# A change to a kernel

A Trainium2 kernel in raw Bass. Each change is traced through the code before it is run; then its result is given, and at the end why.

## The inputs

From the reference program:

~~~python
kernel_name = 'mk_flamingo_gated_d1_seqx_r2_1afa08'
~~~

The reference program's inputs, by name, type and shape:

~~~text
x: float32 [4, 2048, 512]
ctx_1024: float32 [4, 77, 512]
g_xattn: float32 [1]
g_ffn: float32 [1]
L0_xattn_ln_gamma: float32 [512]
L0_xattn_ln_beta: float32 [512]
L0_xattn_w_q: float32 [512, 1024]
L0_xattn_w_kv: float32 [512, 2048]
L0_xattn_w_out: float32 [1024, 512]
L0_xattn_b_out: float32 [512]
L0_xattn_gate: float32 [1]
L0_ffn_gate_w: float32 [10, 512]
L0_ffn_gate_b: float32 [10]
L0_ffn_expert_w: float32 [8, 512, 512]
L0_ffn_expert_b: float32 [8, 512]
~~~

## The kernel

This version passes the check below. Parts that the changes do not touch are left out, as marked.

~~~python
from contextlib import ExitStack
import concourse.bass as bass
from concourse import mybir
from concourse.alu_op_type import AluOpType as ALU
F32 = mybir.dt.float32
F16 = mybir.dt.float16
I32 = mybir.dt.int32
U32 = mybir.dt.uint32
ACT = mybir.ActivationFunctionType
AX_X = mybir.AxisListType.X
P = 128
D = 512
DT = D // P
HEADS = 16
DH = 64
INNER = HEADS * DH
PAIRS = INNER // P
BATCH = 4
SEQ = 2048
KEYS = 77
TOKENS = BATCH * SEQ
TILES = TOKENS // P
TPB = SEQ // P
COLS = HEADS * KEYS
KT = -(-COLS // P)
LAST = COLS - (KT - 1) * P
ROOM = P - LAST
LAST_LO = LAST + (LAST - ROOM)
BANK_HEADS = (6, 5, 5)
HEAD0 = (0, 6, 11)
PT_GROUPS = ((0, 4), (4, 8), (8, 10))
EPS = 1e-5
EXPERTS = 8
GATES = EXPERTS + 2
TOP_K = 2
SPARE_TILES = 16
CHOICE_TILES = EXPERTS * TILES + SPARE_TILES
REGION_ROWS = TILES * P
TABLE_TILES = TOP_K * CHOICE_TILES
TABLE_ROWS = TABLE_TILES * P
NO_ROW = float(1 << 25)
GROUP = 4
GROUPS = TILES // GROUP
RANK0 = 2 * GROUP * GATES
RING = 5
PASSES = -(-(TILES + EXPERTS) // RING)
LIST = PASSES * RING
NO_TOKEN = float(TOKENS)
M_SCALE = 64.0
U_SCALE = 64.0
P_SCALE = 4096.0
G_SCALE = 64.0
W_SCALE = 64.0
PRODUCTS = ((0, 0), (0, 1), (1, 0))
REGION = DT * 2 * COLS
REGIONS = BATCH + 1
W_STEP = COLS
def load_u(engine, u_sb, u_dram, b, g):
    u = u_dram[bass.ds(b, 1)].rearrange("a r l n -> (a r) l n")
    k0, k1 = PT_GROUPS[g]
    whole = min(k1, KT - 1)
    yield engine.dma_start(u_sb[:, k0:whole], u[k0 * P:whole * P].rearrange("(k p) l n -> p k l n", p=P))
    if k1 == KT:
        first = (KT - 1) * P
        yield engine.dma_start(u_sb[0:LAST, KT - 1], u[first:COLS, 0:1].broadcast_to([LAST, 2, D]))
        yield engine.dma_start(u_sb[LAST:P, KT - 1, 0], u[first:first + ROOM, 1])
        yield engine.dma_start(u_sb[LAST:LAST_LO, KT - 1, 1], u[first + ROOM:COLS, 1])
class Rows:
    def __init__(self, stack, nc):
        def sb(name, shape, dt=F32):
            return stack.enter_context(nc.sbuf_tensor(name, shape, dt))
        def sem(name):
            return stack.enter_context(nc.semaphore(name))
# ... lines 74 to 80 stand in the diff
        self.rstd = sb("rstd", [P, 2, 1])
        self.minus_half = sb("minus_half", [P, 1])
        self.z = sb("z", [P, 2, D])
        self.z_parts = sb("z_parts", [P, 2, 2, D], F16)
        self.zT = sb("zT", [P, 2, 2, DT, P], F16)
        self.gate_parts = sb("gate_parts", [P, DT, 2, GATES], F16)
        self.gates = sb("gates", [P, 3])
        self.tanhs = sb("tanhs", [P, 3])
        self.ffn_gain = sb("ffn_gain", [P, 1])
        self.affine_in = sem("affine_in")
        self.half_ready = sem("half_ready")
        self.x_ln_in = [sem(f"x_ln_in{s}") for s in range(2)]
        self.stats_ready = sem("stats_ready")
        self.moments_ready = sem("moments_ready")
        self.spread_ready = sem("spread_ready")
        self.rstd_ready = sem("rstd_ready")
        self.z_ready = sem("z_ready")
        self.affine_done = sem("affine_done")
        self.z_hi_ready = sem("z_hi_ready")
        self.z_lo_ready = sem("z_lo_ready")
        self.zT_in = [sem(f"zT_in{s}") for s in range(2)]
# ... lines 102 to 108 stand in the diff
    C_SCALE, W16, K_SCALE = 16.0, 64.0, 16.0
    KV_CHUNKS, WQ_CHUNKS, WOUT_CHUNKS = 4, 2, 2
    PER_CHUNK = PAIRS // WOUT_CHUNKS
    PAIR_KEYS = 2 * KEYS
    G0 = DT
    K0 = G0 + 1
    V0 = K0 + PAIRS
# ... lines 116 to 123 stand in the diff
        def sb(name, shape, dt=F32):
            return stack.enter_context(nc.sbuf_tensor(name, shape, dt))
        def sem(name):
            return stack.enter_context(nc.semaphore(name))
        CHUNK = 2 * DT * D
        k_parts = arena[:, 0:2 * PAIRS * CK].rearrange("p (l m c) -> p l m c", l=2, m=PAIRS)
        at = [2 * PAIRS * CK] + [REGION + n * CHUNK for n in range(KV_CHUNKS - 1 + WQ_CHUNKS)]
        raws = [arena[:, a:a + CHUNK].bitcast(F32).rearrange("p (t n) -> p t n", t=DT) for a in at]
        raw_kv, raw_wq = raws[:KV_CHUNKS], raws[KV_CHUNKS:]
        at = REGION + (KV_CHUNKS - 1 + WQ_CHUNKS) * CHUNK
        kvw_parts = arena[:, at:at + KV_CHUNKS * CHUNK].rearrange("p (c l t n) -> p c l t n", c=KV_CHUNKS, l=2, t=DT)
        at += KV_CHUNKS * CHUNK
        ctxT = arena[:, at:at + 2 * DT * CK].rearrange("p (l t c) -> p l t c", l=2, t=DT)
        lent = u_sb[:].rearrange("p k l n -> p (k l n)")
        ctx_sb = lent[0:KEYS, 0:2 * BATCH * D].bitcast(F32).rearrange("p (b d) -> p b d", b=BATCH)
        gate_rows = lent[0:GATES, 2 * BATCH * D:2 * (BATCH + 1) * D].bitcast(F32)
# ... lines 140 to 149 stand in the diff
        u_gain = sb("u_gain", [P, 1])
        banks = [stack.enter_context(nc.psum_tensor(f"fold{i}", [P, 512], F32)) for i in range(NB)]
        ctx_in = sem("ctx_in")
        kv_in = [sem(f"kv_in{i}") for i in range(KV_CHUNKS)]
        wq_in = [sem(f"wq_in{i}") for i in range(WQ_CHUNKS)]
        wout_in = [sem(f"wout_in{i}") for i in range(WOUT_CHUNKS)]
        small_in = sem("small_in")
        gate_rows_in = sem("gate_rows_in")
        tanh_ready = sem("tanh_ready")
        gain_ready = sem("gain_ready")
        ones_ready = sem("ones_ready")
        bias_hi_ready = sem("bias_hi_ready")
        bias_lo_ready = sem("bias_lo_ready")
        chunk_hi_ready = sem("chunk_hi_ready")
        chunk_lo_ready = sem("chunk_lo_ready")
        wout_scaled = sem("wout_scaled")
        wout_lo_ready = sem("wout_lo_ready")
        v_clear = sem("v_clear")
        product_ready = sem("product_ready")
        hi_ready = sem("hi_ready")
        lo_ready = sem("lo_ready")
        u_stored = row.u_stored
        fill_ready = sem("fill_ready")
        table_clear = sem("table_clear")
        def by_head(to, part, m, a):
            h = 2 * m + a
            return to[HALVES[a], part, :, h * KEYS:(h + 1) * KEYS]
        def u_job(n):
            b, k = divmod(n, KT)
            return b, k, P if k < KT - 1 else LAST
        def staged(n):
            b, k, _ = u_job(n)
            if b == 0:
                return 0 if k == KT - 1 else None
            return n - KT + 1
        def job(n):
            bank = banks[n % NB]
            if n == G0:
                return [(row.gate_parts[:, :, 0, :], row.gate_parts[:, :, 1, :], row.gate_parts[:, :, 0, :],
                         bank[:, 0:DT * GATES].rearrange("p (t g) -> p t g", t=DT), G_SCALE)]
            if n < K0:
                return [(ctxT[:, 0, n], ctxT[:, 1, n], ctxT[:, 0, n], bank[:, 0:CK], C_SCALE)]
            if n < V0:
                m = n - K0
                return [(k_parts[:, 0, m], k_parts[:, 1, m], k_parts[:, 0, m], bank[:, 0:CK], K_SCALE / (C_SCALE * W16))]
            if n < WQ0:
                m = n - V0
                return [(by_head(v_block, 0, m, a), by_head(v_block, 1, m, a), by_head(v_block, 0, m, a),
                         bank[HALVES[a], 0:CK].rearrange("p (b j) -> p b j", b=BATCH), K_SCALE / (C_SCALE * W16))
                        for a in range(2)]
# ... lines 200 to 213 stand in the diff
            b, k, rows = u_job(n)
            stage = u_stage[:, staged(n) % US]
            if b > 0:
                return [(stage[0:rows], u_dram[b, k * P:k * P + rows])]
            return [(stage[0:LAST, 0:1].broadcast_to([LAST, 2, D]), u_sb[0:LAST, k]),
                    (stage[0:ROOM, 1], u_sb[LAST:P, k, 0]),
                    (stage[ROOM:LAST, 1], u_sb[LAST:LAST_LO, k, 1])]
# ... lines 221 to 227 stand in the diff
        block = stack.enter_context(nc.Block())
        @block.sync
        def _(sp):
            def load_columns(to, src, c, signal):
                sp.dma_start(to, src[:, c * D:(c + 1) * D].rearrange("(t p) n -> p t n", p=P)).then_inc(signal, 16)
            sp.dma_start(ctx_sb[:], ctx.rearrange("b j d -> j b d")).then_inc(ctx_in, 16)
            sp.dma_start(gates[:, 0:1], gate.rearrange("(a b) -> a b", a=1).broadcast_to([P, 1])).then_inc(small_in, 16)
            sp.dma_start(gates[:, 1:2], g_xattn.rearrange("(a b) -> a b", a=1).broadcast_to([P, 1])).then_inc(small_in, 16)
            sp.dma_start(gates[:, 2:3], g_ffn.rearrange("(a b) -> a b", a=1).broadcast_to([P, 1])).then_inc(small_in, 16)
            sp.dma_start(bias[:], b_out.rearrange("(a d) -> a d", a=1)).then_inc(small_in, 16)
            sp.dma_start(gate_rows[:], gate_w).then_inc(gate_rows_in, 16)
            for c in range(KV_CHUNKS):
                load_columns(raw_kv[c], wkv, c, kv_in[c])
            for c in range(WQ_CHUNKS):
                load_columns(raw_wq[c], wq, c, wq_in[c])
            sp.wait_ge(product_ready, K0)
            for c in range(WOUT_CHUNKS):
                sp.dma_start(raw_wout[:, c * PER_CHUNK:(c + 1) * PER_CHUNK],
                             wout[c * PER_CHUNK * P:(c + 1) * PER_CHUNK * P, :].rearrange("(m p) n -> p m n", p=P)).then_inc(
                                 wout_in[c], 16)
            sp.wait_ge(fill_ready, 2)
            sp.dma_start(table.rearrange("(p c r) w -> p c (r w)", p=P, c=FILLS),
                         fill[:].rearrange("p r w -> p (r w)").unsqueeze(1).broadcast_to([P, FILLS, FILL * 4]),
                         ).then_inc(table_clear, 16)
            sp.dma_start(row.gamma[:], ln_gamma.rearrange("(a d) -> a d", a=1).broadcast_to([P, D])).then_inc(
                row.affine_in, 16)
            sp.dma_start(row.beta[:], ln_beta.rearrange("(a d) -> a d", a=1).broadcast_to([P, D])).then_inc(
                row.affine_in, 16)
            for i in range(2):
# ... lines 257 to 264 stand in the diff
                        sp.dma_start(row.x_ln[:, i, :], x_in[(i + 2) * P:(i + 3) * P, :]).then_inc(row.x_ln_in[i], 16)
                if n == TURNED:
                    sp.wait_ge(row.z_hi_ready, 1)
                    sp.wait_ge(row.z_lo_ready, 1)
                    sp.dma_start_transpose(out=row.zT[:, 0].rearrange("p l t q -> p (l t) q"),
                                           in_=row.z_parts[:, 0].rearrange("p l d -> p (l d)")).then_inc(row.zT_in[0], 16)
                if staged(n) is not None:
                    for piece, to in u_pieces(n):
                        sp.dma_start(to, piece).then_inc(u_stored[staged(n) % US], 16)
            sp.wait_ge(u_stored[0], u_stores(0, 0))
            sp.wait_ge(table_clear, 16)
        @block.tensor
        def _(pe):
            def bank(n):
                if n >= NB:
                    pe.wait_ge(hi_ready, n - NB + 1)
                    pe.wait_ge(lo_ready, n - NB + 1)
                return banks[n % NB]
            pe.wait_ge(ctx_in, 16)
            for t in range(DT):
                out = bank(t)
                for b in range(BATCH):
                    last = pe.transpose(out[:, b * KEYS:(b + 1) * KEYS], ctx_sb[:, b, t * P:(t + 1) * P],
                                        ident[0:KEYS, 0:KEYS])
                last.then_inc(product_ready, 1)
            out = bank(G0)
            pe.wait_ge(gate_rows_in, 16)
            for t in range(DT):
                last = pe.transpose(out[:, t * GATES:(t + 1) * GATES], gate_rows[:, t * P:(t + 1) * P],
                                    ident[0:GATES, 0:GATES])
            last.then_inc(product_ready, 1)
            pe.wait_ge(hi_ready, DT)
            pe.wait_ge(lo_ready, DT)
            for m in range(2 * PAIRS):
                out = bank(K0 + m)
                c, col = divmod(m * P, D)
                pe.wait_ge(chunk_hi_ready, c + 1)
                pe.wait_ge(chunk_lo_ready, c + 1)
                for t in range(DT):
                    for wp, cp in PRODUCTS:
                        last = pe.matmul(out[:, 0:CK], kvw_parts[:, c, wp, t, col:col + P], ctxT[:, cp, t, :],
                                         start=(t == 0 and (wp, cp) == PRODUCTS[0]),
                                         stop=(t == DT - 1 and (wp, cp) == PRODUCTS[-1]))
                last.then_inc(product_ready, 1)
            for m in range(PAIRS):
                out = bank(WQ0 + m)
                c, col = divmod(m * P, D)
                pe.wait_ge(wq_in[c], 16)
# ... lines 313 to 339 stand in the diff
                        last = pe.matmul(out[0:mine, :], v_block[:, vp, b, k * P:k * P + mine], wout_parts[:, m, wp, :],
                                         start=((vp, wp) == PRODUCTS[0]), stop=((vp, wp) == PRODUCTS[-1]))
                        if k == 0 and (vp, wp) == PRODUCTS[0]:
# ... lines 343 to 353 stand in the diff
            act.activation(tanhs[:], gates[:], ACT.Tanh).then_inc(tanh_ready, 1)
            act.mul(bias_parts[:, 0], bias[:], W16).then_inc(bias_hi_ready, 1)
            for what, n in ORDER:
                if what == "chunk" and n < KV_CHUNKS:
                    act.wait_ge(kv_in[n], 16)
                    act.mul(kvw_parts[:, n, 0], raw_kv[n], W16).then_inc(chunk_hi_ready, 1)
                    continue
                if what == "chunk":
                    c = n - KV_CHUNKS
                    pairs = slice(c * PER_CHUNK, (c + 1) * PER_CHUNK)
                    act.wait_ge(wout_in[c], 16)
                    act.mul(wout_parts[:, pairs, 0, :], raw_wout[:, pairs], W16).then_inc(chunk_hi_ready, 1)
# ... lines 366 to 374 stand in the diff
                stage_free(act, n)
                act.wait_ge(product_ready, n + 1)
                for hi, lo, hi_there, sums, scale in job(n):
                    last = act.activation(hi, sums, ACT.Copy, scale=scale)
                last.then_inc(hi_ready, 1)
        @block.vector
        def _(dve):
            def measure(i, s):
                dve.wait_ge(row.x_ln_in[s], 16 * (i // 2) + 16)
                dve.bn_stats(row.stats[:, s], row.x_ln[:, s, :]).then_inc(row.stats_ready, 1)
                dve.wait_ge(row.stats_ready, i + 1)
                dve.bn_aggr(row.moments[:, s], row.stats[:, s]).then_inc(row.moments_ready, 1)
                dve.wait_ge(row.moments_ready, i + 1)
                dve.tensor_scalar(row.spread[:, s], row.moments[:, s, 1:2], 1.0 + EPS, EPS * EPS, ALU.mult,
                                  ALU.add).then_inc(row.spread_ready, 1)
            dve.memset(ones_row[:], C_SCALE).then_inc(ones_ready, 1)
            dve.memset(row.minus_half[:], -0.5).then_inc(row.half_ready, 1)
            dve.wait_ge(tanh_ready, 1)
            dve.scalar_tensor_tensor(u_gain[:], tanhs[:, 0:1], U_SCALE / (K_SCALE * W16), tanhs[:, 1:2], ALU.mult,
                                     ALU.mult).then_inc(gain_ready, 1)
            dve.tensor_scalar(row.ffn_gain[:], tanhs[:, 2:3], 1.0 / W_SCALE, None, ALU.mult)
            dve.wait_ge(bias_hi_ready, 1)
            dve.scalar_tensor_tensor(bias_parts[:, 1], bias[:], W16, bias_parts[:, 0], ALU.mult,
                                     ALU.subtract).then_inc(bias_lo_ready, 1)
            for what, n in ORDER:
                if what == "chunk":
                    if n < KV_CHUNKS:
                        dve.wait_ge(chunk_hi_ready, n + 1)
                        dve.scalar_tensor_tensor(kvw_parts[:, n, 1].rearrange("p t n -> p (t n)"),
                                                 raw_kv[n].rearrange("p t n -> p (t n)"), W16,
# ... lines 405 to 416 stand in the diff
                                                 ALU.subtract, ALU.mult).then_inc(row.z_ready, 1)
                    for i in range(2):
                        dve.wait_ge(row.rstd_ready, i + 1)
# ... lines 420 to 426 stand in the diff
                    last = dve.scalar_tensor_tensor(lo, sums, scale, hi_there, ALU.mult, ALU.subtract)
                last.then_inc(lo_ready, 1)
        @block.gpsimd
        def _(pool):
            pool.memset(fill[:], 0.0).then_inc(fill_ready, 1)
            pool.wait_ge(fill_ready, 1)
            pool.memset(fill[:, :, 0:1], NO_TOKEN).then_inc(fill_ready, 1)
            pool.memset(v_block[:].rearrange("p l b c -> p (l b c)").bitcast(F32), 0.0).then_inc(v_clear, 1)
            for c in range(WOUT_CHUNKS):
                pairs = slice(c * PER_CHUNK, (c + 1) * PER_CHUNK)
                pool.wait_ge(chunk_hi_ready, KV_CHUNKS + c + 1)
                pool.tensor_scalar(raw_wout[:, pairs], raw_wout[:, pairs], W16, None, ALU.mult).then_inc(wout_scaled, 1)
                pool.wait_ge(wout_scaled, c + 1)
                pool.tensor_tensor(wout_parts[:, pairs, 1, :], raw_wout[:, pairs], wout_parts[:, pairs, 0, :],
                                   ALU.subtract).then_inc(wout_lo_ready, 1)
            pool.wait_ge(row.half_ready, 1)
            for i in range(2):
                pool.wait_ge(row.spread_ready, i + 1)
                pool.tensor_tensor(row.rstd[:, i], row.spread[:, i], row.minus_half[:], ALU.pow).then_inc(row.rstd_ready, 1)
            for i in range(2):
                pool.wait_ge(row.z_hi_ready, i + 1)
                pool.tensor_tensor(row.z_parts[:, i, 1, :], row.z[:, i, :], row.z_parts[:, i, 0, :],
                                   ALU.subtract).then_inc(row.z_lo_ready, 1)
            pool.wait_ge(row.spread_ready, 3)
            pool.tensor_tensor(row.rstd[:, 0], row.spread[:, 0], row.minus_half[:], ALU.pow).then_inc(row.rstd_ready, 1)
def attend(nc, ident, ident16, x_in, u_dram, m_all, u_sb, comb, gate_b,
           ln, table, placed, ones16, expert_w, w_parts, listing, expert_b, expert_bias, bias_in):
    with ExitStack() as stack:
        def sb(name, shape, dt=F32):
            return stack.enter_context(nc.sbuf_tensor(name, shape, dt))
        def psum(name, shape, dt=F32):
            return stack.enter_context(nc.psum_tensor(name, shape, dt))
        def sem(name):
            return stack.enter_context(nc.semaphore(name))
        w_raw = sb("w_raw", [P, 2, D // 2])
        gamma, beta, x_ln, z, z_parts, zT = ln.gamma, ln.beta, ln.x_ln, ln.z, ln.z_parts, ln.zT
        stats, moments, spread, rstd, minus_half = ln.stats, ln.moments, ln.spread, ln.rstd, ln.minus_half
        gate_parts, ffn_gain = ln.gate_parts, ln.ffn_gain
        x_res = sb("x_res", [P, 2, D])
        top = sb("top", [P, 2, HEADS])
        less = sb("less", [P, 2, HEADS])
        minus_scale = sb("minus_scale", [P, BANK_HEADS[0]])
        expd = sb("expd", [P, 2, COLS])
        total = sb("total", [P, 2, HEADS])
        inverse = sb("inverse", [P, 2, HEADS])
        p_parts = sb("p_parts", [P, 2, KT * P], F16)
        pT = sb("pT", [P, 2, 2, KT, P], F16)
        x_out = sb("x_out", [P, 2, D])
        x_stats = sb("x_stats", [P, 2, 6])
        x_moments = sb("x_moments", [P, GROUP, 2])
        x_spread = sb("x_spread", [P, 2, 1])
        y = sb("y", [P, 2, D])
        y_parts = sb("y_parts", [P, 2, 2, D], F16)
        yT = sb("yT", [P, 2, 2, DT, P], F16)
        gate_bias = sb("gate_bias", [P, GATES])
        logits_hi = sb("logits_hi", [P, GROUP, GATES])
        logits = sb("logits", [P, GROUP, GATES])
        largest = sb("largest", [P, GROUP, 8])
        found = sb("found", [P, GROUP, 8], U32)
        expert = sb("expert", [P, GROUP, TOP_K])
        no_second = sb("no_second", [P, GROUP])
        apart = sb("apart", [P, GROUP])
        moved = sb("moved", [P, GROUP])
        user = sb("user", [P, GROUP, TOP_K])
        kept_moved = sb("kept_moved", [P, GROUP])
        gap = sb("gap", [P, GROUP, TOP_K])
        ratio = sb("ratio", [P, GROUP, TOP_K])
        norms = sb("norms", [P, GROUP, 2])
        onehot = sb("onehot", [P, GROUP, TOP_K * EXPERTS], F16)
        hot_sum = sb("hot_sum", [P, TOP_K * EXPERTS])
        iota_e = sb("iota_e", [P, TOP_K, EXPERTS])
        region = sb("region", [P, TOP_K, EXPERTS])
        iota_t = sb("iota_t", [P, TILES])
        below = sb("below", [P, P], F16)
        place = sb("place", [P, GROUP, TOP_K * EXPERTS])
        mine = sb("mine", [P, GROUP * TOP_K, EXPERTS])
        row = sb("row", [P, GROUP * TOP_K])
        no_row = sb("no_row", [P, GROUP * TOP_K])
        row_f = sb("row_f", [P, GROUP * TOP_K])
        row_whole = sb("row_whole", [P, GROUP * TOP_K], I32)
# ... lines 507 to 513 left out
        scores = [[psum(f"scores{s}_{k}", [P, 512]) for k in range(3)] for s in range(2)]
# ... lines 515 to 595 left out
        def w_half(i, s, part):
            at = part * D + s * (D // 2)
            return w_parts[:, bass.ds(i // 2, 1), at:at + D // 2].rearrange("p a n -> p (a n)")
        def rows(tensor, i):
# ... lines 600 to 602 left out
        def _(sp):
            def load_x_ln(i, s):
                sp.dma_start(x_ln[:, s, :], rows(x_in, i)).then_inc(x_ln_in[s], 16)
            def load_x_res(i, s):
                sp.dma_start(x_res[:, s, :], rows(x_in, i)).then_inc(x_res_in[s], 16)
# ... lines 608 to 644 left out
            def store(i, s):
                sp.wait_ge(x_out_ready, i + 1)
                sp.dma_start(rows(comb, i).rearrange("q (l d) -> q l d", l=2),
# ... lines 648 to 669 left out
            def batch(b, first=False, last=False):
                i0 = b * TPB
                step(i0, 0)
                if first:
                    for u_stored, stores in zip(ln.u_stored, ln.u_stores):
                        sp.wait_ge(u_stored, stores)
# ... lines 676 to 704 left out
        def _(pe):
# ... lines 706 to 719 left out
            def mix_values(i, s):
# ... lines 721 to 723 left out
                for g, (k0, k1) in enumerate(PT_GROUPS):
# ... lines 725 to 743 left out
            def gate(i, s, q, turn):
# ... lines 745 to 753 left out
                bank = gate_bank[:, turn].rearrange("p l g -> p (l g)")
                for t in range(DT):
                    pe.matmul(bank, yT[:, s, 0, t, :], gate_parts[:, t].rearrange("p l g -> p (l g)"), start=(t == 0),
                              stop=False)
                    last = pe.matmul(bank[:, 0:GATES], yT[:, s, 1, t, :], gate_parts[:, t, 0, :], start=False,
# ... lines 759 to 799 left out
        def _(act):
# ... lines 801 to 806 left out
            def exponent(i, s, k):
# ... lines 808 to 810 left out
                for h in range(HEAD0[k], HEAD0[k] + BANK_HEADS[k]):
                    at = (h - HEAD0[k]) * KEYS
                    last = act.activation(expd[:, s, h * KEYS:(h + 1) * KEYS], scores[s][k][:, at:at + KEYS], ACT.Exp,
                                          bias=less[:, s, h:h + 1], scale=1.0 / M_SCALE,
# ... lines 815 to 872 left out
        def _(dve):
# ... lines 874 to 891 left out
            def less_top(i, s, k):
                h0, nh = HEAD0[k], BANK_HEADS[k]
                bank = scores[s][k][:, 0:nh * KEYS].rearrange("p (h j) -> p h j", h=nh)
                dve.wait_ge(scores_ready, 3 * i + k + 1)
                dve.tensor_reduce(top[:, s, h0:h0 + nh], bank, AX_X, ALU.max).then_inc(top_ready, 1)
# ... lines 897 to 899 left out
            def probabilities(i, s):
                e = expd[:, s, :].rearrange("p (h j) -> p h j", h=HEADS)
# ... lines 902 to 904 left out
                dve.scalar_tensor_tensor(e, e, P_SCALE, inverse[:, s].unsqueeze(2).broadcast_to([P, HEADS, KEYS]),
# ... lines 906 to 1215 left out
        def _(pool):
# ... lines 1217 to 1283 left out
class Listing:
    def __init__(self, stack, nc):
        def sb(name, shape, dt=F32):
            return stack.enter_context(nc.sbuf_tensor(name, shape, dt))
# ... lines 1288 to 1297 left out
        self.past = sb("past", [P, LIST, EXPERTS], F16)
# ... lines 1299 to 1320 left out
        for to in self.ends:
# ... lines 1322 to 1341 left out
class Choice:
    def __init__(self, stack, nc, k, x_got, sum_got, yT_banks, out_banks):
        def sem(name):
            return stack.enter_context(nc.semaphore(f"{name}_{k}"))
        def sb(name, shape, dt):
            return stack.enter_context(nc.sbuf_tensor(f"{name}_{k}", shape, dt))
# ... lines 1348 to 1362 left out
def run_experts(nc, ident, ones16, w_parts, slots, expert_bias, bias_in, got_rings, comb, x_final, table, listing):
    R = RING
    EARLY = 4
    LEAD = 4
    TURNS = 3
    with ExitStack() as stack:
        def sb(name, shape, dt=F32):
            return stack.enter_context(nc.sbuf_tensor(name, shape, dt))
# ... lines 1371 to 1373 left out
        yT = sb("expert_yT", [P, TURNS, 2, DT, P], F16)
# ... lines 1375 to 1396 left out
        def at(r, s, n):
            q, place = divmod(s + n, R)
# ... lines 1399 to 1409 left out
        def run(engine, c, step, lead, uses_experts=False):
# ... lines 1411 to 1428 left out
        def _(sp):
            spots = table.rearrange("(p t) w -> p t w", p=P)
            def fetch(k, r, places, signals):
                for s, (place, signal) in enumerate(zip(places, signals)):
# ... lines 1433 to 1456 left out
        def _(pool):
            def gather(signal, to, source, rows):
                pool.indirect_dma_start(to, None, source, bass.IndirectOffsetOnAxis(ap=rows, axis=0),
# ... lines 1460 to 1486 left out
            for c in choices:
                def step(r, s, live, _):
                    if live(LEAD) and not (c.k == 0 and first_pass(r) and s + LEAD < LEAD):
                        _, place, j = at(r, s, LEAD)
                        gathers(c, place, j)
                    if live(-1):
                        _, place, j = at(r, s, -1)
# ... lines 1494 to 1503 left out
        def _(pe):
# ... lines 1505 to 1514 left out
            def multiply(c, j, s, e, first_tiles):
# ... lines 1516 to 1519 left out
                elif c.k == 1:
# ... lines 1521 to 1539 left out
        def _(act):
# ... lines 1541 to 1545 left out
            def normalize(c, r, s, j):
# ... lines 1547 to 1551 left out
                act.activation(y[:, buffer(s), :], c.x_got[:, s, :], ACT.Identity, bias=own[:, 0:1],
# ... lines 1553 to 1556 left out
            for c in choices:
                def step(r, s, live, _):
                    if live(1):
                        high_y(c, R * r + s + 1, buffer(s + 1))
                    if live(2):
                        normalize(c, *at(r, s, 2))
# ... lines 1563 to 1570 left out
        def _(dve):
# ... lines 1572 to 1598 left out
            def name_out(c, r, s, j, first_tiles):
# ... lines 1600 to 1602 left out
                elif c.k == 1:
# ... lines 1604 to 1624 left out
            for c in choices:
                def step(r, s, live, pass_experts):
# ... lines 1627 to 1634 left out
                    if live(R) and not (first_pass(r) and s + R < named):
                        name_token(c, *at(r, s, R))
# ... lines 1637 to 1645 left out
def flamingo_block(nc, x, ctx_1024, g_xattn, g_ffn, L0_xattn_ln_gamma, L0_xattn_ln_beta, L0_xattn_w_q,
# ... lines 1647 to 1650 left out
    u_dram = nc.dram_tensor("u_dram", [BATCH, COLS, 2, D], F16, kind="Internal").ap()
    comb = nc.dram_tensor("comb", [TOKENS, 2 * D], F32, kind="Internal").ap()
    table = nc.dram_tensor("table", [TABLE_ROWS, 4], F32, kind="Internal").ap()
    with ExitStack() as stack:
        ident = stack.enter_context(nc.sbuf_tensor("ident", [P, P], F32))
        ident16 = stack.enter_context(nc.sbuf_tensor("ident16", [P, P], F16))
        ones16 = stack.enter_context(nc.sbuf_tensor("ones16", [P, P], F16))
        placed = stack.enter_context(nc.sbuf_tensor("placed", [P, TOP_K * EXPERTS], F16))
        ident_in = stack.enter_context(nc.semaphore("ident_in"))
        ident16_ready = stack.enter_context(nc.semaphore("ident16_ready"))
        with nc.Block() as block:
            @block.sync
            def _(sp):
                sp.dma_start(ident[:], identity).then_inc(ident_in, 16)
            @block.vector
            def _(dve):
# ... lines 1667 to 1670 left out
        arena = stack.enter_context(nc.sbuf_tensor("arena", [P, REGIONS * REGION], F16))
        m_all = arena[:, REGION:].rearrange("p (b t l c) -> p b t l c", b=BATCH, t=DT, l=2)
        w_parts = arena[:, 0:EXPERTS * DT * W_STEP].rearrange("p (e x) -> p e x", x=W_STEP)
        u_sb = stack.enter_context(nc.sbuf_tensor("u_sb", [P, KT, 2, D], F16))
# ... lines 1675 to 1708 left out
~~~

## The check

Each version is built for the chip and then run in the instruction-level simulator with its race detector on. The run must end, and the outputs must be finite and agree with the reference within bounds. A version can fail by a data race, a semaphore race, a deadlock, NaN or inf, wrong values, a read of memory that it has not written, or a refusal by the build. The simulator fills memory that was never written with NaN and refuses most reads of bytes that still belong to an earlier tile. The race detector takes semaphore waits and drains, with what follows from them, as order. Queue order serves between TensorE's matmuls and transposes, except in the row-tile case below; on another engine it does not order a compute instruction's write after an earlier compute instruction's read, whatever the distance. It also counts as data races, when nothing orders them, two engines on one PSUM bank and 32-partition quadrant, reads included; two matmuls from different row tiles of one tiling mode into one bank and quadrant; and two Pool instructions in which different Q7 cores both read or both write the same 16 partitions, the cores being counted from each operand's start partition. A wait on an engine's compute instruction covers its earlier compute instructions. Most reads of SBUF or PSUM bytes last written under another tensor's name are refused, padding included.

## Change 1, to the kernel above

~~~diff
--- before.py
+++ after.py
@@ -74,7 +74,7 @@
         self.gamma = sb("gamma", [P, D])
         self.beta = sb("beta", [P, D])
         self.x_ln = sb("x_ln", [P, 2, D])
-        self.u_stored = [sem(f"u_stored{i}") for i in range(8)]
+        self.u_stored = [sem(f"u_stored{i}") for i in range(6)]
         self.stats = sb("stats", [P, 2, 6])
         self.moments = sb("moments", [P, 2, 2])
         self.spread = sb("spread", [P, 2, 1])
@@ -102,7 +102,7 @@
 def fold_context(nc, ident, wq, wkv, wout, b_out, gate, g_xattn, ctx, arena, m_all, u_dram, u_sb, table,
                  x_in, ln_gamma, ln_beta, gate_w, g_ffn, row):
     NB = 8
-    US = 8
+    US = 6
     FILL = 66
     FILLS = TABLE_TILES // FILL
     MEASURED, NORMALIZED, SPLIT, TURNED, THIRD = 4, 10, 18, 26, 30
@@ -116,8 +116,15 @@
     WQ0 = V0 + PAIRS
     M0 = WQ0 + PAIRS
     NM = DT * HEADS
-    U0 = M0 + NM
     NU = BATCH * KT
+    M_FIRST = 16
+    turns = [("m", i) for i in range(M_FIRST)]
+    rounds = (NM - M_FIRST) // 2
+    for r in range(rounds):
+        turns += [("m", M_FIRST + 2 * r), ("m", M_FIRST + 2 * r + 1)]
+        turns += [("u", i) for i in range(r * NU // rounds, (r + 1) * NU // rounds)]
+    U_AT = [M0 + n for n, (what, _) in enumerate(turns) if what == "u"]
+    END = M0 + NM + NU
     CK = BATCH * KEYS
     HALVES = (slice(0, DH), slice(DH, P))
     with ExitStack() as stack:
@@ -140,10 +147,10 @@
         raw_wout = lent[:, 0:2 * PAIRS * D].bitcast(F32).rearrange("p (m n) -> p m n", m=PAIRS)
         v_block = sb("v_block", [P, 2, BATCH, COLS], F16)
         wout_parts = sb("wout_parts", [P, PAIRS, 2, D], F16)
+        u_stage = sb("u_stage", [P, US, 2, D], F16)
         wq_parts = sb("wq_parts", [P, 2, PAIRS, D], F16)
-        u_stage = wq_parts[:].rearrange("p l m n -> p (l m n)").rearrange("p (u l n) -> p u l n", u=US, l=2)
         fill = sb("fill", [P, FILL, 4])
-        bias = sb("bias", [1, D])
+        bias = lent[0:1, 2 * PAIRS * D:2 * (PAIRS + 1) * D].bitcast(F32)
         bias_parts = sb("bias_parts", [1, 2, D], F16)
         ones_row = sb("ones_row", [1, KEYS], F16)
         gates, tanhs = row.gates, row.tanhs
@@ -200,14 +207,15 @@
             if n < M0:
                 m = n - WQ0
                 return [(wq_parts[:, 0, m], wq_parts[:, 1, m], wq_parts[:, 0, m], bank[:], W16)]
-            if n < U0:
-                t, h = divmod(n - M0, HEADS)
+            what, i = turns[n - M0]
+            if what == "m":
+                t, h = divmod(i, HEADS)
                 cols = slice(h * KEYS, (h + 1) * KEYS)
                 hi = m_all[:, :, t, 0, cols]
                 return [(hi, m_all[:, :, t, 1, cols], hi, bank[:, 0:CK].rearrange("p (b j) -> p b j", b=BATCH),
                          M_SCALE * DH ** -0.5 / (K_SCALE * W16))]
-            _, k, rows = u_job(n - U0)
-            q = staged(n - U0)
+            _, k, rows = u_job(i)
+            q = staged(i)
             to = u_sb[:, k] if q is None else u_stage[0:rows, q % US]
             return [(to[:, 0], to[:, 1], to[:, 0], bank[0:rows, :], u_gain[0:rows, :])]
         def u_pieces(n):
@@ -221,7 +229,7 @@
         def u_stores(slot, last):
             return 16 * sum(len(u_pieces(n)) for n in range(NU) if staged(n) in range(slot, last + 1, US))
         def stage_free(engine, n):
-            q = staged(n - U0) if n >= U0 else None
+            q = staged(U_AT.index(n)) if n in U_AT else None
             if q is not None and q >= US:
                 engine.wait_ge(u_stored[q % US], u_stores(q % US, q - US))
         row.u_stores = [u_stores(s, NU) for s in range(US)]
@@ -257,8 +265,8 @@
                 sp.dma_start(row.x_ln[:, i, :], x_in[i * P:(i + 1) * P, :]).then_inc(row.x_ln_in[i], 16)
             for n in range(NU):
                 if staged(n) is not None:
-                    sp.wait_ge(hi_ready, U0 + n + 1)
-                    sp.wait_ge(lo_ready, U0 + n + 1)
+                    sp.wait_ge(hi_ready, U_AT[n] + 1)
+                    sp.wait_ge(lo_ready, U_AT[n] + 1)
                 if n == NORMALIZED:
                     for i in range(2):
                         sp.wait_ge(row.z_ready, i + 1)
@@ -313,27 +321,29 @@
                 for t in range(DT):
                     last = pe.transpose(out[:, t * P:(t + 1) * P], raw_wq[c][:, t, col:col + P], ident[:])
                 last.then_inc(product_ready, 1)
-            pe.wait_ge(hi_ready, M0)
-            pe.wait_ge(lo_ready, M0)
-            for n in range(0, NM, 2):
-                t, h = divmod(n, HEADS)
+            def multiply_m(i, at):
+                t, h = divmod(i, HEADS)
                 m = h // 2
-                outs = [bank(M0 + n), bank(M0 + n + 1)]
+                if t == 0:
+                    pe.wait_ge(hi_ready, WQ0 + m + 1)
+                    pe.wait_ge(lo_ready, WQ0 + m + 1)
+                outs = [bank(at), bank(at + 1)]
                 for wp, kp in PRODUCTS:
                     for a, half in enumerate(HALVES):
                         last = pe.matmul(outs[a][:, 0:CK], wq_parts[half, wp, m, t * P:(t + 1) * P], k_parts[half, kp, m, :],
                                          start=((wp, kp) == PRODUCTS[0]), stop=((wp, kp) == PRODUCTS[-1]))
                         if (wp, kp) == PRODUCTS[-1]:
                             last.then_inc(product_ready, 1)
-            pe.wait_ge(ones_ready, 1)
-            pe.wait_ge(bias_lo_ready, 1)
-            for n in range(NU):
-                b, k, rows = u_job(n)
+            def multiply_u(i, at):
+                b, k, rows = u_job(i)
+                if i == 0:
+                    pe.wait_ge(ones_ready, 1)
+                    pe.wait_ge(bias_lo_ready, 1)
                 if b == 0:
                     c = (k * P + rows - 1) // PAIR_KEYS // PER_CHUNK
                     pe.wait_ge(chunk_hi_ready, KV_CHUNKS + c + 1)
                     pe.wait_ge(wout_lo_ready, c + 1)
-                out = bank(U0 + n)
+                out = bank(at)
                 for m in range((k * P + rows - 1) // PAIR_KEYS, k * P // PAIR_KEYS - 1, -1):
                     mine = min(rows, (m + 1) * PAIR_KEYS - k * P)
                     for vp, wp in PRODUCTS:
@@ -343,11 +353,16 @@
                             for part in range(2):
                                 pe.matmul(out[0:KEYS, :], ones_row[:], bias_parts[:, part], start=False, stop=False)
                 last.then_inc(product_ready, 1)
+            for at, (what, i) in enumerate(turns, M0):
+                if what == "u":
+                    multiply_u(i, at)
+                elif i % 2 == 0:
+                    multiply_m(i, at)
         def jobs(first, end):
             return [("job", n) for n in range(first, end)]
         ORDER = (jobs(0, K0) + [("chunk", 0), ("chunk", 1)] + jobs(K0, K0 + 4) + [("chunk", 2)]
                  + jobs(K0 + 4, K0 + 8) + [("chunk", 3)] + jobs(K0 + 8, M0 + 8) + [("chunk", 4)]
-                 + jobs(M0 + 8, M0 + 20) + [("chunk", 5)] + jobs(M0 + 20, U0 + NU))
+                 + jobs(M0 + 8, M0 + 16) + [("chunk", 5)] + jobs(M0 + 16, END))
         @block.scalar
         def _(act):
             act.wait_ge(small_in, 64)
@@ -366,9 +381,9 @@
                     continue
                 if n == V0:
                     act.wait_ge(v_clear, 1)
-                if n == U0:
+                if n == U_AT[0]:
                     act.wait_ge(gain_ready, 1)
-                if n == U0 + SPLIT:
+                if n == U_AT[SPLIT]:
                     for i in range(2):
                         act.wait_ge(row.affine_done, i + 1)
                         act.copy(row.z_parts[:, i, 0, :], row.z[:, i, :]).then_inc(row.z_hi_ready, 1)
@@ -405,12 +420,12 @@
                                                  kvw_parts[:, n, 0].rearrange("p t n -> p (t n)"), ALU.mult,
                                                  ALU.subtract).then_inc(chunk_lo_ready, 1)
                     continue
-                if n == U0:
+                if n == U_AT[0]:
                     dve.wait_ge(gain_ready, 1)
-                if n == U0 + MEASURED:
+                if n == U_AT[MEASURED]:
                     for i in range(2):
                         measure(i, i)
-                if n == U0 + NORMALIZED:
+                if n == U_AT[NORMALIZED]:
                     dve.wait_ge(row.affine_in, 32)
                     for i in range(2):
                         dve.scalar_tensor_tensor(row.z[:, i, :], row.x_ln[:, i, :], row.moments[:, i, 0:1], row.gamma[:],
@@ -420,7 +435,7 @@
                         dve.wait_ge(row.z_ready, i + 1)
                         dve.scalar_tensor_tensor(row.z[:, i, :], row.z[:, i, :], row.rstd[:, i], row.beta[:], ALU.mult,
                                                  ALU.add).then_inc(row.affine_done, 1)
-                if n == U0 + THIRD:
+                if n == U_AT[THIRD]:
                     measure(2, 0)
                 dve.wait_ge(hi_ready, n + 1)
                 for hi, lo, hi_there, sums, scale in job(n):
~~~

### Trace

**1. The hunks.**
- `u_stored`: 8 semaphores become 6, and `US` goes from 8 to 6.
- `turns`, `U_AT`, `END`: M jobs (64) and U jobs (40) are interleaved after the first 16 M. `U0` goes.
- SBUF: `u_stage` becomes its own tensor instead of a view of `wq_parts`. `bias` becomes a view of `u_sb` through `lent`.
- `job` and `stage_free` are re-indexed through `turns` and `U_AT`.
- SP: store waits use `U_AT[n] + 1`.
- PE: the M0 waits become `WQ0 + m + 1` waits at t == 0. The loops become `multiply_m` and `multiply_u`, dispatched by `turns`.
- `ORDER`: chunk 5 moves to after job M0+15.
- ACT and DVE: the special points move to `U_AT[...]`.

**2. The order list.** KT = 10, NU = 40, `rounds` = 24. Round 0 gives M16, M17, then U range(0, 1). Round 1 gives M18, M19, U1, U2. Round 12 gives U20 only (20 to 21). Round 23 gives M62, M63, U38, U39. All 64 + 40 = 104 positions are filled, so `END = M0 + NM + NU` agrees. `U_AT[0]` is M0+18, `U_AT[1]` M0+21, `U_AT[2]` M0+22. M pairs stay adjacent with even i first, so `multiply_m(i, at)` fills `at` and `at + 1` and odd i is skipped. The two halves increment `product_ready` in order, and each U job increments it once. The count therefore equals position + 1 at every job, which ACT's `product_ready, n + 1` needs.

**3. PSUM banks.** Can a bank be refilled early, or two row tiles meet in one? `bank(at)` waits `hi_ready` and `lo_ready` at at-7, meaning job at-8 was read by both engines. The pair's row tiles (partitions 0–63 and 64–127) go to banks at%8 and (at+1)%8, which differ for any `at`, even or odd. DVE reads a bank only after `dve.wait_ge(hi_ready, n + 1)`, so ACT and DVE do not share one at once.

**4. The weaker wait before M.** PE used to wait for M0; beside its `bank` waits, M pair m now waits only for job WQ0+m. That matmul reads `wq_parts[half, wp, m]` and `k_parts[half, kp, m]`. The former is written by job WQ0+m, and the K jobs are earlier still. All eight m are awaited over t = 0, the first 16 jobs, so t = 1 to 3 need nothing further. `v_block` jobs also precede WQ0, so U is covered.

Does an M result now overwrite a live arena byte? `m_all` starts at REGION and covers `raw_kv[1:]`, `raw_wq`, `kvw_parts` and `ctxT`. ACT writes M0 only after `product_ready` M0+1. PE issued all eight WQ transposes before that matmul, and by the check's rule a wait on an engine's compute instruction covers its earlier compute instructions. DVE's chunk reads led to `chunk_lo_ready`, on which PE waited; ACT's led to `chunk_hi_ready` likewise. `k_parts` lies below REGION (4928 < 9856 elements). No live byte is touched.

**5. U interleaved with `raw_wout`.** `u_sb[:, k]` covers elements 1024k to 1024k+1023, the same bytes as `raw_wout` pair k for k < 8. U0 to U3 give c = 0: for k = 3, 511 // 154 = 3, and 3 // 4 = 0. They wait `chunk_hi_ready` 5 and `wout_lo_ready` 1, then overwrite pairs 0–3, whose readers have finished. U4 gives 639 // 154 = 4, c = 1, and waits 6 and 2 before pairs 4–7 are overwritten. ACT's chunk 5 follows job M0+15, before U0 at M0+18, so these waits can be met. Neither chunk depends on a U job, so no cycle forms.

**6. `bias` inside `u_sb`.** Its elements are 8192 to 9215 of partition 0. `raw_wout` ends at 8192 and `gate_rows` at 5120, so no DMA into `lent` meets it. It is written by the SP DMA under the name `u_sb`; ACT waits `small_in` 64, and DVE waits `bias_hi_ready` behind that. The overwriter is U8. ACT's U8 waits a PE product, and PE waited `bias_lo_ready` at i == 0, which covers DVE's read and the ACT read before it. DVE's own later write waits `hi_ready`, which carries the same order. The race is closed by `pe.wait_ge(bias_lo_ready, 1)`. The fp32 view starts at byte 16384 of the tensor, so it is aligned.

**7. Six stage slots.** U9 is q = 0 with three pieces (48); U10 is q = 1; U39 is q = 30. At q = 6, `stage_free` waits `u_stores(0, 0)` = 48. At q = 18, slot 0, the sum is 48 + 16 + 16 = 80 for q = 0, 6, 12. At q = 30 it is 112. Could a later store stand in for an earlier one? The q = 6 store is issued only after its job, which waited for 48, so increments to one slot are serial. SP stores after both `hi_ready` and `lo_ready` reach `U_AT[n] + 1`, so DVE's read of the high half also precedes reuse. `row.u_stores` and `ln.u_stored` both have six entries, which suits the `zip`.

**8. Side work.** SP at n = 10 waits for U10, then `z_ready`, which DVE raises before U10's low half. Pool's `rstd` follows `spread_ready` from U4. ACT at U18 waits `affine_done` from U10. SP at 26 waits for the splits. The third measure at U30 waits for the reload SP issued at 10. Every wait looks to an earlier position.

**9. Stores in flight when fold ends.** SP's last wait on `u_stored` covers slot 0's first store only, and the stage bytes are then freed to `attend`. Is `u_stage` placed where those stores were not before? Before, `wq_parts` began after `v_block` (19712) and `wout_parts` (16384), at offset 36096, and held all eight slots. `u_stage` is inserted at that same offset and takes 12288 of those 16384 bytes. `attend`'s printed tensors put `x_spread`, `y`, `y_parts` and about all of `yT` there, all already over in-flight slots. The wait over all `u_stored` in `batch` remains; the rest of that ordering stands in omitted lines, but no new byte is exposed to it. `fill` moved, and `table_clear` is still awaited.

**10. Space.** Counting small tensors at 32-byte multiples:
- persistent: 1056 (identities, `placed`) + 98560 (`arena`) + 20480 (`u_sb`) + 20928 (`Rows`) = 141024;
- fold: 19712 + 16384 + 12288 + 16384 + 1056 + 2048 + 160 + 32 = 68064.

The sum is 209088. The Trainium skill's SBUF page leaves about 208 KiB usable per partition, so about 3,700 bytes remain. Whether other persistent tensors precede the fold stands in omitted lines; the printed ones fit.

**11. Weighing.** No fault was found on the printed lines. The riskiest new access is U8's write over `bias`, closed by `bias_lo_ready` on PE; next are the U writes over `raw_wout`, closed by `wout_lo_ready`. The thin space margin is the main residual doubt. The forecast is a pass.

Verdict before the run: it passes the check (chance of passing: 86 in 100).

### Result

The version passed the check. It also gave the right result on a Trainium2 chip.

## Why change 1 passed

A near version failed with a data race:

~~~text
RaceCondition: Single-core race (core 0)
WRITE(iota_e) without proper synchronization with prior op READ(u_stage) that updates u_stored1 to 80, but this WRITE only waited on u_stored1 >= 64. The prior op is SDMA packets on HWDGE queue of SP (qSPDynamicHW) engines 0,1,2,3,4,5,6,7,8,9,10,11,12,13,14,15 (#50 on engine 0).
Prior Instruction I-182 :  SP DMACopy wait:S[lo_ready]>=122 out=[dt.float16@u_dram_set+4308992:[[1024, 128], [1, 1024]]] in=[dt.float16@u_stage_set+1024:[[6144, 128], [1, 1024]]] queue=qSPDynamicHW mode=Copy oob_is_err=True cce_op=AluOpType.bypass single_packet=False ant_dge_precooked=True  update:S[u_stored1]+=16
[cut]
~~~

From that version to this one:

~~~diff
--- before.py
+++ after.py
@@ -148,6 +148,6 @@
         v_block = sb("v_block", [P, 2, BATCH, COLS], F16)
         wout_parts = sb("wout_parts", [P, PAIRS, 2, D], F16)
+        u_stage = sb("u_stage", [P, US, 2, D], F16)
         wq_parts = sb("wq_parts", [P, 2, PAIRS, D], F16)
-        u_stage = sb("u_stage", [P, US, 2, D], F16)
         fill = sb("fill", [P, FILL, 4])
         bias = lent[0:1, 2 * PAIRS * D:2 * (PAIRS + 1) * D].bitcast(F32)
~~~

The weak place is the end of the fold. SP leaves it after `sp.wait_ge(u_stored[0], u_stores(0, 0))`, which is 48 on slot 0. The last store of each slot may then still be reading `u_stage` when `attend` reuses the bytes.

The message shows this. Its read is slot 1 (`u_stage_set+1024`), issued after `lo_ready` 122 = `U_AT[34]` + 1, so q = 25, the store that brings `u_stored1` to 80. The write of `iota_e` had behind it only 64, which is `u_stores(1, 19)`, the value `stage_free` demands for q = 25. The rule is the check's: a DMA's read and a later compute write of the same bytes need an order that comes from waits or drains.

The two versions differ only in the place of `u_stage = sb(...)`. After `wq_parts` it starts at 36096 + 16384 = 52480 within the fold. Before it, it starts at 36096 and takes 12288 of the 16384 bytes that the passing kernel's eight-slot stage, a view of `wq_parts`, already held. `iota_e` no longer meets an unfinished store.

Tensors over the old bytes are likely written only behind `for u_stored, stores in zip(ln.u_stored, ln.u_stores)` in `batch`; those writers are left out. The chip ran this version correctly; the near version on a chip: not run.

The trace in hindsight. The forecast was right. Step 9 decided it: the new stage lies inside the old stage's bytes, so "no new byte is exposed".

One statement there is false: "`x_spread`, `y`, `y_parts` and about all of `yT` there". It takes `attend` to start where the fold did. With the trace's 32-byte rounding that puts `iota_e` at 49536, below the near stage's start, yet the message has it meet slot 1 (54528 to 56576). `attend` therefore likely starts about 4.9 to 7.0 KB higher, and `yT` (44320 plus that) lies past 48384. The containment argument does not need the list.

Step 11 ranked `bias` and `raw_wout` as riskiest instead of this placement. Steps 9 and 10 leaned on left-out lines; the build settles the space.

To carry over. When a DMA staging buffer gets its own allocation and its last stores are still unawaited at scope end, check which later tensors take its bytes, and whether their writers wait for each slot's final count.
